# A change to a kernel

A Trainium2 kernel in raw Bass. Each change is traced through the code before it is run; then its result is given, and at the end why.

## The inputs

The reference program's inputs, by name, type and shape:

~~~text
x: float32 [16, 64, 512]
ctx_4096: float32 [16, 128, 512]
L0_xattn_Wq: float32 [512, 4096]
L0_xattn_Wk: float32 [512, 512]
L0_xattn_Wv: float32 [512, 512]
L0_xattn_Wo: float32 [4096, 512]
L0_attn_wq: float32 [512, 512]
L0_attn_wk: float32 [512, 512]
L0_attn_wv: float32 [512, 512]
L0_attn_wo: float32 [512, 512]
L0_ffn_router_weight: float32 [64, 512]
L0_ffn_router_bias: float32 [64]
L0_ffn_expert_bias: float32 [64, 512]
~~~

## The kernel

This version passes the check below. Parts that the changes do not touch are left out, as marked.

~~~python
from contextlib import ExitStack
import concourse.bass as bass
from concourse import mybir
import numpy as np
F32 = mybir.dt.float32
F32R = mybir.dt.float32r
ALU = mybir.AluOpType
ACT = mybir.ActivationFunctionType
AX = mybir.AxisListType
P = 128
D = 512
KT = D // P
B, NL, NC = 16, 64, 128
NK = NL + NC
TT = B * NL // P
HK, G, HD = 4, 8, 128
XS = float(HD) ** -0.5
SD = 16
E = 64
KV = 2 * NK + 3 * HD
EPS = 1e-5
PASSES = ((0, 0), (0, 1), (1, 0))
# ... lines 23 to 33 left out
def latents(seq):
    return seq[:, :, NC:NC + P]
def stage_keys_values(nc, env):
    ctx = ExitStack()
    with ctx:
        def sb(name, shape, dt=F32):
            return ctx.enter_context(nc.sbuf_tensor(name, shape, dt))
        def ps(name):
            return ctx.enter_context(nc.psum_tensor(name, [P, 512], F32))
        def sem(name):
            return ctx.enter_context(nc.semaphore(name))
        x1, xnT, ident = env["x1"], env["xnT"], env["ident"]
# ... lines 46 to 84 left out
        def _(sp):
            def load(t, i):
                wait_pos(sp, xn_ready, t - 1)
                sp.dma_start(x1[:, bass.ds(t, 1), :], env["x"][bass.ds(t, 1)].rearrange("t p d -> p t d"))\
                    .then_inc(x_in[i], 16)
                wait_pos(sp, ctx_low, t - 1)
                sp.dma_start(ctx_f[i][:], env["ctxT"][bass.ds(t, 1)].rearrange("t p c -> p (t c)")
                             .rearrange("p (k b n) -> p k b n", k=KT, b=2)).then_inc(ctx_in[i], 16)
            def store(t, i):
                wait_apart(sp, k_out, HK * (t + 1))
                sp.wait_ge(v_out, 3 * (t + 1))
                sp.dma_start(env["kv_dram"][bass.ds(t, 1)].rearrange("t p c -> p (t c)"),
                             kv[i][:].rearrange("p h c -> p (h c)")).then_inc(kv_stored[i], 16)
            load(0, 0)
            sp.dma_start(wv_f[:], env["wv"].rearrange("(k p) n -> p k n", p=P)).then_inc(w_in[1], 16)
            sp.dma_start(wk_f[:], env["wk"].rearrange("(k p) n -> p k n", p=P)).then_inc(w_in[0], 16)
            load(1, 1)
            with sp.Fori(0, TT // 2 - 1) as tb:
                for i in range(2):
                    load(2 * tb + 2 + i, i)
                    store(2 * tb + i, i)
            for i in range(2):
                store(TT - 2 + i, i)
            for i in range(2):
                sp.wait_ge(kv_stored[i], 16 * (TT // 2))
        @block.gpsimd
        def _(pool):
            pool.memset(ident[:], 0.0).then_inc(ident_ready, 1)
            pool.wait_ge(ident_ready, 1)
            pool.affine_select(out=ident[:], in_=ident[:], compare_op=ALU.not_equal, fill=1.0, base=0,
                               pattern=[[-1, P]], channel_multiplier=1).then_inc(ident_ready, 1)
            pool.memset(minus_half[:], -0.5).then_inc(ident_ready, 1)
            def inverse_deviation(t, i):
                wait_apart(pool, ln_steps, 2 * t + 2)
                pool.tensor_scalar(var[:, i, :], mv[:, i, 1:2], EPS, None, ALU.add).then_inc(var_ready, 1)
                pool.wait_ge(var_ready, t + 1)
                pool.tensor_tensor(rstd[:, i, :], var[:, i, :], minus_half[:], ALU.pow).then_inc(rstd_ready, 1)
            def keep_latents(t, i):
                pool.wait_ge(lat_low, t + 1)
                for n in range(2):
                    last = pool.tensor_copy(xnT[n][:, :, bass.ds(t * P, P)], latents(seq[i][n]).bitcast(F32))
                last.then_inc(lat_kept, 1)
            pool.wait_ge(ident_ready, 3)
            inverse_deviation(0, 0)
            inverse_deviation(1, 1)
            with pool.Fori(0, TT // 2 - 1) as tb:
                for i in range(2):
                    inverse_deviation(2 * tb + 2 + i, i)
                    keep_latents(2 * tb + i, i)
            keep_latents(TT - 2, 0)
            keep_latents(TT - 1, 1)
        @block.scalar
        def _(act):
            def split_ctx(tb, i):
                t = 2 * tb + i
                act.wait_ge(ctx_in[i], 16 * (tb + 1))
                wait_pos(act, v_ps, 3 * (t - 1))
                act.activation(contexts(seq[i][0]), ctx_f[i][:], ACT.Copy).then_inc(ctx_high, 1)
            def split_latents(tb, i):
                t = 2 * tb + i
                act.wait_ge(xnT_ps, t + 1)
                wait_pos(act, lat_kept, t - 1)
                act.activation(latents(seq[i][0]), ps_t[:].rearrange("p (k n) -> p k n", k=KT),
                               ACT.Copy).then_inc(lat_high, 1)
            def values_out(tb, i):
                t = 2 * tb + i
                wait_pos(act, kv_stored[i], 16 * tb)
                for c in range(3):
                    act.wait_ge(v_ps, 3 * t + c + 1)
                    act.activation(kv[i][:, :, 2 * NK + c * HD:2 * NK + (c + 1) * HD],
                                   ps_v[c][:].rearrange("p (h d) -> p h d", h=HK), ACT.Copy).then_inc(v_out, 1)
            split_ctx(0, 0)
            for n, (f, w) in enumerate(((wv_f, wv), (wk_f, wk))):
                act.wait_ge(w_in[1 - n], 16)
                act.activation(w[0][:], f[:], ACT.Copy).then_inc(w_high, 1)
            split_latents(0, 0)
            split_ctx(0, 1)
            def two_tiles(tb):
                for i in range(2):
                    values_out(tb, i)
                    split_latents(tb + i, 1 - i)
                    split_ctx(tb + 1, i)
            two_tiles(0)
            with act.Fori(1, TT // 2 - 1) as tb:
                two_tiles(tb)
            values_out(TT // 2 - 1, 0)
            split_latents(TT // 2 - 1, 1)
            values_out(TT // 2 - 1, 1)
# ... lines 173 to 209 left out
            def two_tiles(tb):
                for i in range(2):
                    keys_out(tb, i)
                    split_latents(tb + i, 1 - i)
                    layernorm(tb + 1, i)
                    split_ctx(tb + 1, i)
# ... lines 216 to 222 left out
        def _(pe):
            def transposes(t, i):
                pe.wait_ge(xn_ready, t + 1)
                wait_pos(pe, lat_low, t)
                for k in range(KT):
                    last = pe.transpose(ps_t[:, k * P:(k + 1) * P], xn[:, i, k * P:(k + 1) * P], ident[:])
                last.then_inc(xnT_ps, 1)
            def value(t, i, c):
                wait_pos(pe, v_out, 3 * (t - 1) + c + 1)
                n = 0
                for a, b in PASSES:
                    for k in range(KT):
                        last = pe.matmul(ps_v[c][:], seq[i][a][:, k, (0, 2 * P, P)[c]:][:, 0:P], wv[b][:, k, :], start=(n == 0), stop=(n == 3 * KT - 1))
                        n += 1
                last.then_inc(v_ps, 1)
            def keys(t, i, h):
                wait_pos(pe, k_out, HK * t + h - 1)
                n = 0
                for a, b in PASSES:
                    for k in range(KT):
                        last = pe.matmul(ps_k[h % 2][:, 0:2 * NK], wk[a][:, k, h * HD:(h + 1) * HD],
                                         seq[i][b][:, k, :], start=(n == 0), stop=(n == 3 * KT - 1))
                        n += 1
                last.then_inc(k_ps, 1)
            def step(t, i, first=False, last=False):
                pe.wait_ge(ctx_low, t + 1)
                if first:
                    pe.wait_ge(w_low, 1)
                value(t, i, 0)
                if not last:
                    transposes(t + 1, 1 - i)
                value(t, i, 1)
                if first:
                    pe.wait_ge(w_low, 2)
                pe.wait_ge(lat_low, t + 1)
                for h in range(HK):
                    keys(t, i, h)
                value(t, i, 2)
            pe.wait_ge(ident_ready, 2)
            transposes(0, 0)
            step(0, 0, first=True)
            step(1, 1)
            with pe.Fori(1, TT // 2 - 1) as tb:
                for i in range(2):
                    step(2 * tb + i, i)
            step(TT - 2, 0)
            step(TT - 1, 1, last=True)
def stage_cross_attention(nc, env):
    ctx = ExitStack()
    with ctx:
        def sb(name, shape, dt=F32):
            return ctx.enter_context(nc.sbuf_tensor(name, shape, dt))
        def ps(name):
            return ctx.enter_context(nc.psum_tensor(name, [P, 512], F32))
        def sem(name):
            return ctx.enter_context(nc.semaphore(name))
        HALF = TT // 2
        HT = HALF * P
        STEPS = HK * B
        BODIES = STEPS // 4
        VO = 2 * NK
        WO_RING = G + 4
        x1, xnT, ident = env["x1"], env["xnT"], env["ident"]
# ... lines 286 to 326 left out
        def _(sp):
            def load_wq(c, i):
                wait_pos(sp, wq_low, c - 1)
                row = (c // (2 * G)) * G + c % G
                sp.dma_start(wq_f[:, i], env["wq"][bass.ds(row, 1)].rearrange("r p (k d) -> p (r k) d", k=KT))\
                    .then_inc(wq_in[i], 16)
            def load_kv(pair, i):
                wait_pos(sp, kv_low, pair - 1)
                t, h = pair % TT, pair // TT
                sp.dma_start(kv_f[:, i, :], env["kv_dram"][bass.ds(t, 1), :, bass.ds(h * KV, KV)]
                             .rearrange("t p c -> p (t c)")).then_inc(kv_in[i], 16)
            load_wq(0, 0)
            load_wq(1, 1)
            load_kv(0, 0)
            load_kv(1, 1)
            for c in range(2, G + 2):
                load_wq(c, c % 2)
            def body(bi, more_wq=4, more_kv=2):
                for k in range(4):
                    if k < more_wq:
                        load_wq(4 * bi + k + G + 2, k % 2)
                    if k % 2 and k // 2 < more_kv:
                        load_kv(2 * bi + 2 + k // 2, k // 2)
            with sp.Fori(0, BODIES - 3) as bi:
                body(bi)
            body(BODIES - 3, more_wq=2)
            body(BODIES - 2, more_wq=0)
        @block.gpsimd
        def _(pool):
            def load_wo(w, i):
                wait_pos(pool, wo_low, w - 1)
                pool.dma_start(wo_f[:, i, :], env["wo"][bass.ds(w * HD, HD), :]).then_inc(wo_in[i], 16)
            def split_wo(w, i):
                pool.wait_ge(wo_in[i], 16 * (w // 2 + 1))
                old = w - WO_RING
                wait_apart(pool, y_head, (old // G * TT + TT - 1) * G + old % G + 1)
                place = bass.ds(w % WO_RING, 1)
                pool.tensor_copy(wo[0][:, place, :], wo_f[:, i:i + 1, :]).then_inc(wo_high, 1)
                wait_apart(pool, wo_high, w + 1)
                pool.tensor_tensor(wo[1][:, place, :], wo_f[:, i:i + 1, :], wo[0][:, place, :].bitcast(F32),
                                   ALU.subtract).then_inc(wo_low, 1)
            load_wo(0, 0)
            load_wo(1, 1)
            for w in range(WO_RING):
                split_wo(w, w % 2)
                load_wo(w + 2, w % 2)
            with pool.Fori(WO_RING // 2, HK * G // 2 - 1) as half:
                for i in range(2):
                    split_wo(2 * half + i, i)
                    load_wo(2 * half + i + 2, i)
            for i in range(2):
                split_wo(HK * G - 2 + i, i)
        def step_queries(bi, k):
            return q_all[:, bass.ds((bi // 2) % 2, 1), :, bass.ds((bi % 2) * 4 * NL + k * NL, NL)]\
                .rearrange("p a g t -> p (a g) t")
        def before(bi, k):
            return (bi, k - 1) if k else (bi - 1, 3)
        def after(bi, k):
# ... lines 385 to 459 left out
        def _(dve):
# ... lines 461 to 464 left out
            def low_kv(pair, i):
                dve.wait_ge(kv_high, pair + 1)
                dve.tensor_tensor(kv[1][:, i, :], kv_f[:, i, :], kv[0][:, i, :].bitcast(F32), ALU.subtract)\
                    .then_inc(kv_low, 1)
            def low_q(bi, k):
                dve.wait_ge(q_high, 4 * bi + k + 1)
                dve.tensor_tensor(q[1][:, k % 2], step_queries(bi, k), q[0][:, k % 2].bitcast(F32), ALU.subtract)\
                    .then_inc(q_low, 1)
# ... lines 473 to 479 left out
            def normalise(bi, k):
# ... lines 481 to 487 left out
                last.then_inc(probs_ready, 1)
            def low_probs(bi, k):
                n, rows = 4 * bi + k, slice(k % 2 * NL, k % 2 * NL + NL)
                dve.wait_ge(pT_high, 2 * n + 1)
                dve.tensor_tensor(pT_ctx[1][:], ps_tc[:], pT_ctx[0][:].bitcast(F32), ALU.subtract).then_inc(pT_low, 1)
                dve.wait_ge(pT_high, 2 * n + 2)
                dve.tensor_tensor(pT_lat[1][rows, :], ps_tl[rows, :], pT_lat[0][rows, :].bitcast(F32), ALU.subtract)\
                    .then_inc(pT_low, 1)
            def add_output(pair):
                dve.wait_ge(y_head, (pair + 1) * G)
                xt = x1[:, bass.ds(pair % TT, 1), :].rearrange("p t d -> p (t d)")
                dve.tensor_tensor(xt, ps_y[:], xt, ALU.add).then_inc(x_added, 1)
            def low_out(bi, k):
                dve.wait_ge(oT_high, 4 * bi + k + 1)
                cols = slice(k % 2 * NL, (k % 2 + 1) * NL)
                dve.tensor_tensor(oT[1][:, k // 2, :, cols], ps_o[:].rearrange("p (g t) -> p g t", g=G),
                                  oT[0][:, k // 2, :, cols].bitcast(F32), ALU.subtract).then_inc(oT_low, 1)
# ... lines 505 to 536 left out
        def _(pe):
# ... lines 538 to 541 left out
            def queries(c, i, half):
                pe.wait_ge(wq_low, c + 1)
                wait_pos(pe, q_out, c - 1)
                product(ps_q[i][:], [(wq[a][:, i, t, :], xnT[b][:, t, bass.ds(half * HT, HT)])
                                     for a, b in PASSES for t in range(KT)]).then_inc(q_ps, 1)
            def scores(bi, k):
                n, pair = 4 * bi + k, 2 * bi + k // 2
                keys = slice(k % 2 * NK, (k % 2 + 1) * NK)
                if k % 2 == 0:
                    pe.wait_ge(kv_low, pair + 1)
                pe.wait_ge(q_low, n + 1)
                for j in range(4):
                    if j % 2 == 0:
                        wait_pos(pe, exp_done, 4 * (n - 1) + j + 2)
                    last = product(ps_s[j // 2][:, (j % 2) * NK:(j % 2 + 1) * NK],
                                   [(q[a][:, k % 2, 2 * j:2 * j + 2, :].rearrange("p g t -> p (g t)"),
                                     kv[b][:, k // 2, keys]) for a, b in PASSES])
                    if j % 2:
                        last.then_inc(s_ps, 1)
            def transposes(bi, k):
# ... lines 562 to 574 left out
                last.then_inc(pT_ps, 1)
            def output_product(pair, i, heads):
                if 0 in heads:
                    pe.wait_ge(oT_low, 2 * (pair + 1))
                    wait_pos(pe, x_added, pair)
                for g in heads:
                    w = pair // TT * G + g
                    pe.wait_ge(wo_low, w + 1)
                    for n, (a, b) in enumerate(PASSES):
                        last = pe.matmul(ps_y[:], oT[a][:, i, g, :], wo[b][:, bass.ds(w % WO_RING, 1), :]
                                         .rearrange("p w d -> p (w d)"), start=(g == 0 and n == 0),
                                         stop=(g == G - 1 and n == 2))
                    last.then_inc(y_head, 1)
# ... lines 588 to 621 left out
            body(BODIES - 1, next_queries=False, last=True)
            output_product(STEPS // 2 - 1, 1, range(G))
def stage_self_attention(nc, env):
    ctx = ExitStack()
    with ctx:
        def sb(name, shape, dt=F32):
            return ctx.enter_context(nc.sbuf_tensor(name, shape, dt))
        def ps(name):
            return ctx.enter_context(nc.psum_tensor(name, [P, 512], F32))
        def sem(name):
            return ctx.enter_context(nc.semaphore(name))
        x1, ident, minus_half = env["x1"], env["ident"], env["minus_half"]
# ... lines 634 to 655 left out
        ps_t = ps("c_ps_t")
        ps_p = [ps(f"c_ps_p{i}") for i in range(2)]
        ps_s = [ps(f"c_ps_s{i}") for i in range(2)]
        ps_pt = ps("c_ps_pt")
# ... lines 660 to 668 left out
        xT_ps, xT_high, xT_low = sem("c_xT_ps"), sem("c_xT_high"), sem("c_xT_low")
        kp_ps, qp_ps, vp_ps = sem("kp_ps"), sem("qp_ps"), sem("vp_ps")
        k_turned, q_turned = sem("k_turned"), sem("q_turned")
        k_rot, q_rot = sem("k_rot"), sem("q_rot")
        kT_ps, kT_high, kT_low = sem("c_kT_ps"), sem("c_kT_high"), sem("c_kT_low")
        qT_ps, qz_high, qz_low = sem("c_qT_ps"), sem("c_qz_high"), sem("c_qz_low")
        kblk_ready = sem("kblk_ready")
        v_out = sem("v_out_c")
        v_swapped = sem("v_swapped")
# ... lines 678 to 683 left out
        o_ps, oT_high, oT_low = sem("c_o_ps"), sem("c_oT_high"), sem("c_oT_low")
        y_ps, x_added = sem("c_y_ps"), sem("c_x_added")
        block = ctx.enter_context(nc.Block())
        def tile(t):
            return x1[:, bass.ds(t, 1), :].rearrange("p t d -> p (t d)")
        def is_last(t):
            return isinstance(t, int) and t == TT - 1
        def has_two_after(t):
            return not isinstance(t, int) or t < TT - 2
        def run(eng, slot):
            def two_tiles(tb):
                for i in range(2):
                    for o in range(4):
                        slot(2 * tb + i, i, o)
            two_tiles(0)
            with eng.Fori(1, TT // 2 - 1) as tb:
                two_tiles(tb)
            two_tiles(TT // 2 - 1)
        def value_block(i, j, h):
            rows = slice(h * NL, (h + 1) * NL)
            src = (v_f if j == h else v_swap)[rows, :]
            def heads(a):
                return a.rearrange("p (g h d) -> p g h d", h=2, d=SD)[:, :, h, :]
            return [heads(vz[i][p][rows, j, :]) for p in range(2)], heads(src)
        def own_columns(a):
            return a[:].rearrange("p o j (c n) -> p o (j c) n", c=2)[:, :, 0:4:3, :]
        def batches(a):
            return a[:].rearrange("p (o j n) -> p o j n", o=4, j=2)
        def output_block(o, q):
            rows = slice(32 * q, 32 * q + 32)
            return rows, ps_o[o % 2][rows, :].rearrange("p (j q n) -> p j q n", j=2, q=4)[:, :, q, :]
        @block.sync
        def _(sp):
            for n in names:
                sp.dma_start(w_f[n][:], env["c_w" + n].rearrange("(k p) n -> p k n", p=P)).then_inc(w_in[n], 16)
            for i, (dst, src) in enumerate(((cos, "cos"), (sin, "sin"), (bmask, "bmask"), (cmask_f, "cmask"))):
                sp.dma_start(dst[:], env[src]).then_inc(table_in[i], 16)
            def swap(t):
                sp.wait_ge(v_out, t + 1)
                wait_pos(sp, vz_low, t)
                for h in range(2):
                    sp.dma_start(v_swap[h * NL:(h + 1) * NL, :], v_f[(1 - h) * NL:(2 - h) * NL, :])\
                        .then_inc(v_swapped, 16)
            swap(0)
            with sp.Fori(1, TT) as t:
                swap(t)
        @block.gpsimd
        def _(pool):
            def inverse_deviation(t):
                wait_apart(pool, stats_ready, 2 * t + 2)
                pool.tensor_scalar(var[:], mv[:, 1:2], EPS, None, ALU.add).then_inc(var_ready, 1)
                pool.wait_ge(var_ready, t + 1)
                pool.tensor_tensor(rstd[:], var[:], minus_half[:], ALU.pow).then_inc(rstd_ready, 1)
            def rotate(t, n, turned, rot):
                pool.wait_ge(turned, t + 1)
                pool.tensor_tensor(rot_a[n][:], rot_a[n][:], rot_b[n][:], ALU.add).then_inc(rot, 1)
            def spread_keys(t, s):
                pool.wait_ge(kT_low, t + 1)
                wait_pos(pool, s_ps, 2 * (2 * t + s - 1))
                for p in range(2):
                    k = kT[p][:, 2 * s:2 * s + 2, :].rearrange("p a (j n) -> p (a j) n", j=2).bitcast(F32)
                    last = pool.tensor_tensor(kblk[s][p][:], k.unsqueeze(2).broadcast_to([P, 4, 4, NL]),
                                              bmask[:].unsqueeze(1).unsqueeze(3).broadcast_to([P, 4, 4, NL]), ALU.mult)
                last.then_inc(kblk_ready, 1)
            def low_values(t, i):
                pool.wait_ge(vz_high, t + 1)
                for h in range(2):
                    if h:
                        pool.wait_ge(kblk_ready, 2 * t + 1)
                        pool.wait_ge(vz_even, t + 1)
                    for j in range(2):
                        dst, src = value_block(i, j, h)
                        last = pool.tensor_tensor(dst[1], src, dst[0].bitcast(F32), ALU.subtract)
                    last.then_inc(vz_low if h else vz_even, 1)
                pool.wait_ge(vz_low, t + 1)
            for i in range(2):
                for p in range(2):
                    pool.memset(qz[i][p][:].bitcast(F32), 0.0)
                    last = pool.memset(vz[i][p][:].bitcast(F32), 0.0)
            last.then_inc(zeroed, 1)
            inverse_deviation(0)
            inverse_deviation(1)
            pool.wait_ge(table_in[2], 16)
            rotate(0, "k", k_turned, k_rot)
            rotate(0, "q", q_turned, q_rot)
            spread_keys(0, 0)
            low_values(0, 0)
            spread_keys(0, 1)
            def slot(t, i, o):
                if is_last(t):
                    return
                if o == 0:
                    rotate(t + 1, "k", k_turned, k_rot)
                if o == 1:
                    rotate(t + 1, "q", q_turned, q_rot)
                    if has_two_after(t):
                        inverse_deviation(t + 2)
                if o == 2:
                    spread_keys(t + 1, 0)
                if o == 3:
                    low_values(t + 1, 1 - i)
                    spread_keys(t + 1, 1)
            run(pool, slot)
        @block.scalar
        def _(act):
            def copy(out, in_):
                return act.activation(out, in_, ACT.Copy)
            def split_w(n):
                act.wait_ge(w_in[n], 16)
                copy(w[n][0][:], w_f[n][:]).then_inc(w_high, 1)
            def high_x(t):
                act.wait_ge(xT_ps, t + 1)
                wait_pos(act, vp_ps, t)
                copy(xT[0][:].rearrange("p k n -> p (k n)"), ps_t[:]).then_inc(xT_high, 1)
            def high_k(t):
                act.wait_ge(kT_ps, t + 1)
                wait_pos(act, kblk_ready, 2 * t)
                copy(kT[0][:].rearrange("p k n -> p (k n)"), ps_t[:]).then_inc(kT_high, 1)
            def high_q(t, i):
                act.wait_ge(qT_ps, t + 1)
                wait_pos(act, s_ps, 4 * (t - 1))
                copy(own_columns(qz[i][0]), batches(ps_t)).then_inc(qz_high, 1)
            def values_out(t):
                act.wait_ge(vp_ps, t + 1)
                wait_pos(act, vz_low, t)
                copy(v_f[:], ps_p[0][:]).then_inc(v_out, 1)
            def high_values(t, i):
                act.wait_ge(v_swapped, 32 * (t + 1))
                wait_pos(act, o_ps, 4 * (t - 1))
                for j in range(2):
                    for h in range(2):
                        dst, src = value_block(i, j, h)
                        last = copy(dst[0], src)
                last.then_inc(vz_high, 1)
            def exponential(m, b):
                act.wait_ge(sub_done, m + 1)
                act.activation(probs[b][:], probs[b][:], ACT.Exp, scale=float(SD) ** -0.5).then_inc(exp_done, 1)
            def high_probs(m):
                act.wait_ge(pT_ps, m + 1)
                wait_pos(act, o_ps, m)
                copy(pT[0][:].rearrange("p k n -> p (k n)"), ps_pt[:]).then_inc(pT_high, 1)
            def high_out(t, i, o):
                m = 4 * t + o
                act.wait_ge(o_ps, m + 1)
                if o == 0:
                    wait_pos(act, y_ps, t - 1)
                for q in range(4):
                    rows, src = output_block(o, q)
                    last = copy(oT[0][rows, i, o, :].rearrange("p (j n) -> p j n", j=2), src)
                last.then_inc(oT_high, 1)
            split_w("k")
            split_w("q")
            high_x(0)
            act.wait_ge(table_in[3], 16)
            copy(cmask[:], cmask_f[:])
            copy(ident_r[:], ident[:]).then_inc(tables, 1)
            split_w("v")
            act.wait_ge(zeroed, 1)
            high_k(0)
            high_q(0, 0)
            split_w("o")
            values_out(0)
            high_x(1)
            high_values(0, 0)
            exponential(0, 0)
            def slot(t, i, o):
                m = 4 * t + o
                if not (is_last(t) and o == 3):
                    exponential(m + 1, (o + 1) % 2)
                if o == 2 and not is_last(t):
                    high_q(t + 1, 1 - i)
                high_probs(m)
                if o == 1 and not is_last(t):
                    high_k(t + 1)
                if o == 2 and not is_last(t):
                    values_out(t + 1)
                if o == 3 and has_two_after(t):
                    high_x(t + 2)
                high_out(t, i, o)
                if o == 3 and not is_last(t):
                    high_values(t + 1, 1 - i)
            run(act, slot)
        @block.vector
        def _(dve):
            def sub(out, a, b):
                return dve.tensor_tensor(out, a, b.bitcast(F32), ALU.subtract)
            def low_w(n):
                dve.wait_ge(w_high, names.index(n) + 1)
                sub(w[n][1][:], w_f[n][:], w[n][0][:]).then_inc(w_low, 1)
            def statistics(t):
                wait_pos(dve, xn_ready, t)
                dve.bn_stats(stats[:], tile(t)).then_inc(stats_ready, 1)
                wait_apart(dve, stats_ready, 2 * t + 1)
                dve.bn_aggr(mv[:], stats[:]).then_inc(stats_ready, 1)
            def normalised(t):
                dve.wait_ge(rstd_ready, t + 1)
                wait_pos(dve, xT_ps, t)
                dve.tensor_scalar(xn[:], tile(t), mv[:, 0:1], rstd[:], ALU.subtract, ALU.mult).then_inc(xn_ready, 1)
            def flat(a):
                return a[:].rearrange("p k n -> p (k n)")
            def low_x(t):
                dve.wait_ge(xT_high, t + 1)
                sub(flat(xT[1]), ps_t[:], flat(xT[0])).then_inc(xT_low, 1)
            def turn(t, n, proj, bank, turned, rot_T):
                dve.wait_ge(proj, t + 1)
                wait_pos(dve, rot_T, t)
                heads = "p (h d) -> p h d"
                dve.tensor_tensor(rot_a[n][:].rearrange(heads, d=SD), bank[:].rearrange(heads, d=SD),
                                  cos[:].unsqueeze(1).broadcast_to([P, D // SD, SD]), ALU.mult)
                pairs = "p (h c e) -> p h c e"
                for e in range(2):
                    last = dve.tensor_tensor(
                        rot_b[n][:].rearrange(pairs, c=SD // 2, e=2)[:, :, :, e],
                        bank[:].rearrange(pairs, c=SD // 2, e=2)[:, :, :, 1 - e],
                        sin[:].rearrange("p (c e) -> p c e", e=2)[:, :, e].unsqueeze(1)
                        .broadcast_to([P, D // SD, SD // 2]), ALU.mult)
                last.then_inc(turned, 1)
            def low_k(t):
                dve.wait_ge(kT_high, t + 1)
                sub(flat(kT[1]), ps_t[:], flat(kT[0])).then_inc(kT_low, 1)
            def low_q(t, i):
                dve.wait_ge(qz_high, t + 1)
                sub(own_columns(qz[i][1]), batches(ps_t), own_columns(qz[i][0])).then_inc(qz_low, 1)
            def per_head(a, b):
                return a[:, b, :].unsqueeze(2).broadcast_to([P, 8, NL])
            def heads(a):
                return a[:].rearrange("p (h n) -> p h n", h=8)
            def subtract_max(m, b):
                dve.wait_ge(s_ps, m + 1)
                dve.tensor_reduce(nmax[:, b, :], heads(ps_s[b]), AX.X, ALU.max, negate=True).then_inc(max_ready, 1)
                dve.wait_ge(max_ready, m + 1)
                wait_pos(dve, pT_ps, m - 1)
                dve.tensor_tensor(heads(probs[b]), heads(ps_s[b]), per_head(nmax, b), ALU.add).then_inc(sub_done, 1)
            def divide_by_sum(m, b):
                dve.wait_ge(exp_done, m + 1)
                dve.tensor_reduce(psum_p[:, b, :], heads(probs[b]), AX.X, ALU.add).then_inc(sum_ready, 1)
                dve.wait_ge(sum_ready, m + 1)
                dve.reciprocal(rsum[:, b, :], psum_p[:, b, :]).then_inc(rsum_ready, 1)
                dve.wait_ge(rsum_ready, m + 1)
                dve.tensor_tensor(heads(probs[b]), heads(probs[b]), per_head(rsum, b), ALU.mult)\
                    .then_inc(probs_ready, 1)
            def low_probs(m):
                dve.wait_ge(pT_high, m + 1)
                sub(flat(pT[1]), ps_pt[:], flat(pT[0])).then_inc(pT_low, 1)
            def low_out(t, i, o):
                m = 4 * t + o
                dve.wait_ge(oT_high, m + 1)
                for q in range(4):
                    rows, src = output_block(o, q)
                    dst = [oT[p][rows, i, o, :].rearrange("p (j n) -> p j n", j=2) for p in range(2)]
                    last = sub(dst[1], src, dst[0])
                last.then_inc(oT_low, 1)
            def add_output(t):
                dve.wait_ge(y_ps, t + 1)
                dve.tensor_tensor(tile(t), ps_p[1][:], tile(t), ALU.add).then_inc(x_added, 1)
            statistics(0)
            normalised(0)
            statistics(1)
            low_w("k")
            low_x(0)
            low_w("q")
            normalised(1)
            for i in range(2):
                dve.wait_ge(table_in[i], 16)
            turn(0, "k", kp_ps, ps_p[0], k_turned, kT_ps)
            low_w("v")
            turn(0, "q", qp_ps, ps_p[1], q_turned, qT_ps)
            dve.wait_ge(zeroed, 1)
            low_k(0)
            low_q(0, 0)
            low_w("o")
            low_x(1)
            subtract_max(0, 0)
            divide_by_sum(0, 0)
            def slot(t, i, o):
                m = 4 * t + o
                last, more = is_last(t) and o == 3, not is_last(t)
                if not last:
                    subtract_max(m + 1, (o + 1) % 2)
                if o == 1 and has_two_after(t):
                    statistics(t + 2)
                if o == 2 and more:
                    low_q(t + 1, 1 - i)
                if not last:
                    divide_by_sum(m + 1, (o + 1) % 2)
                if o == 0 and more:
                    turn(t + 1, "k", kp_ps, ps_p[0], k_turned, kT_ps)
                low_probs(m)
                if o == 1 and more:
                    turn(t + 1, "q", qp_ps, ps_p[1], q_turned, qT_ps)
                    low_k(t + 1)
                if o == 2 and has_two_after(t):
                    normalised(t + 2)
                if o == 3:
                    if not (isinstance(t, int) and t == 0):
                        add_output(t - 1)
                    if has_two_after(t):
                        low_x(t + 2)
                low_out(t, i, o)
            run(dve, slot)
            add_output(TT - 1)
        @block.tensor
        def _(pe):
            def turn_tile(src, done):
                for k in range(KT):
                    last = pe.transpose(ps_t[:, k * P:(k + 1) * P], src[:, k * P:(k + 1) * P], ident[:])
                last.then_inc(done, 1)
            def project(n, bank, done):
                ops = [(a, b, k) for a, b in PASSES for k in range(KT)]
                for c, (a, b, k) in enumerate(ops):
                    last = pe.matmul(bank[:], xT[a][:, k, :], w[n][b][:, k, :], start=(c == 0),
                                     stop=(c == len(ops) - 1))
                last.then_inc(done, 1)
            def x_turned(t):
                pe.wait_ge(xn_ready, t + 1)
                wait_pos(pe, qz_low, t)
                turn_tile(xn, xT_ps)
            def k_project(t):
                pe.wait_ge(xT_low, t + 1)
                wait_pos(pe, v_out, t)
                project("k", ps_p[0], kp_ps)
            def q_project(t):
                wait_pos(pe, x_added, t - 2)
                project("q", ps_p[1], qp_ps)
            def v_project(t):
                pe.wait_ge(k_turned, t + 1)
                project("v", ps_p[0], vp_ps)
            def k_turn(t):
                pe.wait_ge(k_rot, t + 1)
                pe.wait_ge(xT_low, t + 1)
                turn_tile(rot_a["k"], kT_ps)
            def q_turn(t):
                pe.wait_ge(q_rot, t + 1)
                pe.wait_ge(kT_low, t + 1)
                turn_tile(rot_a["q"], qT_ps)
            def scores(t, i, o):
                m, s, b = 4 * t + o, o // 2, o % 2
                rows = slice(b * NL, (b + 1) * NL)
                if o % 2 == 0:
                    pe.wait_ge(kblk_ready, 2 * t + s + 1)
                if o == 0:
                    pe.wait_ge(qz_low, t + 1)
                wait_pos(pe, sub_done, m - 1)
                pe.matmul(ps_s[b][:], ident_r[:], cmask[:], start=True, stop=False, skip_group_check=True)
                ops = [(x, j, p, r) for x in range(2) for j in range(2) for p, r in PASSES]
                for c, (x, j, p, r) in enumerate(ops):
                    last = pe.matmul(ps_s[b][:, x * 256:(x + 1) * 256], qz[i][p][rows, 2 * s + x, j, :],
                                     kblk[s][r][rows, 2 * x + j, :, :].rearrange("p h n -> p (h n)"), start=False,
                                     stop=(c == len(ops) - 1), skip_group_check=True)
                last.then_inc(s_ps, 1)
            def probs_turned(m, b):
                pe.wait_ge(probs_ready, m + 1)
                wait_pos(pe, pT_low, m)
                for q in range(4):
                    last = pe.transpose(ps_pt[:, q * P:(q + 1) * P], probs[b][:, q * P:(q + 1) * P], ident[:])
                last.then_inc(pT_ps, 1)
            def outputs(t, i, o):
# ... lines 1041 to 1049 left out
                last.then_inc(o_ps, 1)
            def output_product(t, i):
                pe.wait_ge(oT_low, 4 * (t + 1))
                if isinstance(t, int) and t + 3 > TT:
                    pe.wait_ge(x_added, t)
                else:
                    pe.wait_ge(q_turned, t + 3)
                for c, (a, b, k) in enumerate([(a, b, k) for a, b in PASSES for k in range(4)]):
                    last = pe.matmul(ps_p[1][:], oT[a][:, i, k, :], w["o"][b][:, k, :], start=(c == 0), stop=(c == 11))
                last.then_inc(y_ps, 1)
            x_turned(0)
            pe.wait_ge(w_low, 1)
            k_project(0)
            pe.wait_ge(w_low, 2)
            q_project(0)
            k_turn(0)
            pe.wait_ge(w_low, 3)
            v_project(0)
            q_turn(0)
            x_turned(1)
            pe.wait_ge(tables, 1)
            scores(0, 0, 0)
            pe.wait_ge(w_low, 4)
            def slot(t, i, o):
                last, more = is_last(t) and o == 3, not is_last(t)
                if not last:
                    scores(t + (o + 1) // 4, (i + (o + 1) // 4) % 2, (o + 1) % 4)
                if o == 0 and more:
                    k_project(t + 1)
                if o == 1 and more:
                    q_project(t + 1)
                if o == 2 and more:
                    q_turn(t + 1)
                    v_project(t + 1)
                if o == 3 and not (isinstance(t, int) and t == 0):
                    output_product(t - 1, 1 - i)
                probs_turned(4 * t + o, o % 2)
                if o == 1 and more:
                    k_turn(t + 1)
                if o == 3 and has_two_after(t):
                    x_turned(t + 2)
                outputs(t, i, o)
            run(pe, slot)
            output_product(TT - 1, 1)
def stage_experts(nc, env):
    ctx = ExitStack()
    with ctx:
        def sb(name, shape, dt=F32):
            return ctx.enter_context(nc.sbuf_tensor(name, shape, dt))
        def ps(name):
            return ctx.enter_context(nc.psum_tensor(name, [P, 512], F32))
        def sem(name):
            return ctx.enter_context(nc.semaphore(name))
        x1, ident, minus_half = env["x1"], env["ident"], env["minus_half"]
        rw_f = sb("rw_f", [P, KT, E])
        rw = [sb(f"rw_{p}", [P, KT, E], F32R) for p in "hl"]
        eb_f = sb("eb_f", [E, D])
        eb = [sb(f"eb_{p}", [E, D], F32R) for p in "hl"]
        rbias = sb("rbias", [P, E])
# ... lines 1109 to 1134 left out
        def run(eng, slot):
            def two_tiles(tb):
                for i in range(2):
                    slot(2 * tb + i, i)
            two_tiles(0)
            with eng.Fori(1, TT // 2 - 1) as tb:
                two_tiles(tb)
            two_tiles(TT // 2 - 1)
        def exists(t):
            return not isinstance(t, int) or t < TT
        @block.sync
        def _(sp):
            sp.dma_start(rw_f[:], env["router_wT"].rearrange("(k p) e -> p k e", p=P)).then_inc(w_in[0], 16)
            sp.dma_start(eb_f[:], env["expert_bias"]).then_inc(w_in[1], 16)
            sp.dma_start(rbias[:], env["router_bias"].unsqueeze(0).broadcast_to([P, E])).then_inc(w_in[2], 16)
            def store(t, i):
                sp.wait_ge(y_ready, t + 1)
                sp.dma_start(env["out"][bass.ds(t, 1)].rearrange("t p d -> p (t d)"), y[:, i, :])\
                    .then_inc(stored[i], 16)
            run(sp, store)
            for i in range(2):
                sp.wait_ge(stored[i], 16 * (TT // 2))
        @block.gpsimd
        def _(pool):
            def inverse_deviation(t):
                wait_apart(pool, stats_ready, 2 * t + 2)
                pool.tensor_scalar(var[:], mv[:, 1:2], EPS, None, ALU.add).then_inc(var_ready, 1)
                pool.wait_ge(var_ready, t + 1)
                pool.tensor_tensor(rstd[:], var[:], minus_half[:], ALU.pow).then_inc(rstd_ready, 1)
            inverse_deviation(0)
            with pool.Fori(1, TT) as t:
                inverse_deviation(t)
        @block.scalar
        def _(act):
            def copy(out, in_):
                return act.activation(out, in_, ACT.Copy)
            def high_x(t):
                act.wait_ge(xT_ps, t + 1)
                wait_pos(act, l_ps, t)
                copy(xT[0][:].rearrange("p k n -> p (k n)"), ps_t[:]).then_inc(xT_high, 1)
            act.wait_ge(w_in[0], 16)
            copy(rw[0][:], rw_f[:]).then_inc(w_high, 1)
            act.wait_ge(w_in[1], 16)
            copy(eb[0][:], eb_f[:]).then_inc(w_high, 1)
            high_x(0)
            def slot(t, i):
                act.wait_ge(steps, 7 * t + 2)
                act.activation(probs[:], logits[:], ACT.Exp, bias=nmax[:], accum_out=psum_p[:]).then_inc(exp_done, 1)
                if exists(t + 1):
                    high_x(t + 1)
                act.wait_ge(wT_ps, t + 1)
                wait_pos(act, y_ps, t)
                copy(wT[0][:], ps_w[0:E, 0:P]).then_inc(wT_high, 1)
            run(act, slot)
        @block.vector
        def _(dve):
            def sub(out, a, b):
                return dve.tensor_tensor(out, a, b.bitcast(F32), ALU.subtract)
            def statistics(t):
                wait_pos(dve, xn_ready, t)
                dve.bn_stats(stats[:], tile(t)).then_inc(stats_ready, 1)
                wait_apart(dve, stats_ready, 2 * t + 1)
                dve.bn_aggr(mv[:], stats[:]).then_inc(stats_ready, 1)
            def normalised(t, i):
                dve.wait_ge(rstd_ready, t + 1)
                wait_pos(dve, y_part, t - 1)
                dve.tensor_scalar(xn[:, i, :], tile(t), mv[:, 0:1], rstd[:], ALU.subtract, ALU.mult)\
                    .then_inc(xn_ready, 1)
            def low_x(t):
                dve.wait_ge(xT_high, t + 1)
                sub(xT[1][:].rearrange("p k n -> p (k n)"), ps_t[:], xT[0][:].rearrange("p k n -> p (k n)"))\
                    .then_inc(xT_low, 1)
            statistics(0)
            normalised(0, 0)
            statistics(1)
            dve.wait_ge(w_high, 1)
            sub(rw[1][:], rw_f[:], rw[0][:]).then_inc(w_low, 1)
            low_x(0)
            normalised(1, 1)
            dve.wait_ge(w_high, 2)
            sub(eb[1][:], eb_f[:], eb[0][:]).then_inc(w_low, 1)
            dve.wait_ge(w_in[2], 16)
            def slot(t, i):
                def step(n, instruction):
                    instruction.then_inc(steps, 1)
                    wait_apart(dve, steps, 7 * t + n)
                dve.wait_ge(l_ps, t + 1)
                wait_pos(dve, exp_done, t)
                step(1, dve.tensor_tensor(logits[:], ps_l[:, 0:E], rbias[:], ALU.add))
                dve.tensor_reduce(nmax[:], logits[:], AX.X, ALU.max, negate=True).then_inc(steps, 1)
                if exists(t + 2):
                    statistics(t + 2)
                dve.wait_ge(exp_done, t + 1)
                step(3, dve.reciprocal(rsum[:], psum_p[:]))
                step(4, dve.tensor_scalar(probs[:], probs[:], rsum[:], None, ALU.mult))
                step(5, dve.max(top[:], probs[:]))
                step(6, dve.match_replace(rest[:], top[:], probs[:], 0.0))
                wait_pos(dve, wT_ps, t)
                dve.tensor_tensor(chosen[:], probs[:], rest[:], ALU.subtract).then_inc(chosen_ready, 1)
                step(7, dve.tensor_reduce(wsum[:], top[:], AX.X, ALU.add))
                if exists(t + 1):
                    low_x(t + 1)
                wait_pos(dve, stored[i], 16 * (t // 2))
                dve.scalar_tensor_tensor(y[:, i, :], xn[:, i, :], wsum[:], tile(t), ALU.mult, ALU.add)\
                    .then_inc(y_part, 1)
                dve.wait_ge(wT_high, t + 1)
                sub(wT[1][:], ps_w[0:E, 0:P], wT[0][:]).then_inc(wT_low, 1)
                if exists(t + 2):
                    normalised(t + 2, i)
                dve.wait_ge(y_ps, t + 1)
                dve.wait_ge(y_part, t + 1)
                dve.tensor_tensor(y[:, i, :], y[:, i, :], ps_y[:], ALU.add).then_inc(y_ready, 1)
            run(dve, slot)
        @block.tensor
        def _(pe):
            def x_turned(t, i):
                pe.wait_ge(xn_ready, t + 1)
                wait_pos(pe, xT_low, t)
                for k in range(KT):
                    last = pe.transpose(ps_t[:, k * P:(k + 1) * P], xn[:, i, k * P:(k + 1) * P], ident[:])
                last.then_inc(xT_ps, 1)
            def router(t):
                pe.wait_ge(xT_low, t + 1)
                wait_pos(pe, steps, 7 * (t - 1) + 1)
                for c, (a, b, k) in enumerate([(a, b, k) for a, b in PASSES for k in range(KT)]):
                    last = pe.matmul(ps_l[:, 0:E], xT[a][:, k, :], rw[b][:, k, :], start=(c == 0), stop=(c == 11))
                last.then_inc(l_ps, 1)
            x_turned(0, 0)
            pe.wait_ge(w_low, 1)
            router(0)
            pe.wait_ge(w_low, 2)
            def slot(t, i):
                if exists(t + 1):
                    x_turned(t + 1, 1 - i)
                wait_apart(pe, chosen_ready, t + 1)
                wait_pos(pe, wT_low, t)
                pe.transpose(ps_w[0:E, 0:P], chosen[:], ident[:]).then_inc(wT_ps, 1)
                if exists(t + 1):
                    router(t + 1)
                pe.wait_ge(wT_low, t + 1)
                wait_pos(pe, y_ready, t)
                for c, (a, b) in enumerate(PASSES):
                    last = pe.matmul(ps_y[:], wT[a][:], eb[b][:], start=(c == 0), stop=(c == 2))
                last.then_inc(y_ps, 1)
            run(pe, slot)
def build(nc, **env):
    with ExitStack() as ctx:
        def sb(name, shape, dt=F32):
            return ctx.enter_context(nc.sbuf_tensor(name, shape, dt))
        env["ident"] = sb("ident", [P, P])
        env["minus_half"] = sb("minus_half", [P, 1])
        env["x1"] = sb("x1", [P, TT, D])
        with ExitStack() as latents_kept:
            env["xnT"] = [latents_kept.enter_context(nc.sbuf_tensor(f"xnT_{n}", [P, KT, TT * P], F32R)) for n in "hl"]
# ... lines 1289 to 1292 left out
def kernel(**inputs):
# ... lines 1294 to 1299 left out
    arrays = dict(
# ... lines 1301 to 1308 left out
        sin=np.repeat(np.sin(angle), 2, axis=1) * np.tile(np.array([-1, 1], np.float32), SD // 2),
        bmask=(half[:, None] // SD == np.arange(4)).astype(np.float32),
        cmask=np.tile(np.where(half[:, None] >= np.arange(NL), 0, -1e30).astype(np.float32), (1, 8)),
# ... lines 1312 to 1314 left out
    env = {n: nc.dram_tensor(f"in_{n}", v.shape, mybir.dt.from_np(v.dtype), kind="ExternalInput").ap()
           for n, v in arrays.items()}
    env["kv_dram"] = nc.dram_tensor("kv_dram", (TT, P, HK * KV), F32, kind="Internal").ap()
    env["out"] = nc.dram_tensor("out", (TT, P, D), F32, kind="ExternalOutput").ap()
# ... lines 1319 to 1322 left out
~~~

## The check

Each version is built for the chip and then run in the instruction-level simulator with its race detector on. The run must end, and the outputs must be finite and agree with the reference within bounds. A version can fail by a data race, a semaphore race, a deadlock, NaN or inf, wrong values, a read of memory that it has not written, or a refusal by the build. The simulator fills memory that was never written with NaN and refuses most reads of bytes that still belong to an earlier tile.

## Change 1, to the kernel above

~~~diff
--- before.py
+++ after.py
@@ -699,6 +699,8 @@
             with eng.Fori(1, TT // 2 - 1) as tb:
                 two_tiles(tb)
             two_tiles(TT // 2 - 1)
+        def before(t, i, o):
+            return (t, i, o - 1) if o else (t - 1, 1 - i, 3)
         def value_block(i, j, h):
             rows = slice(h * NL, (h + 1) * NL)
             src = (v_f if j == h else v_swap)[rows, :]
@@ -749,7 +751,7 @@
                 pool.wait_ge(vz_high, t + 1)
                 for h in range(2):
                     if h:
-                        pool.wait_ge(kblk_ready, 2 * t + 1)
+                        pool.wait_ge(kblk_ready, 2 * t + 2)
                         pool.wait_ge(vz_even, t + 1)
                     for j in range(2):
                         dst, src = value_block(i, j, h)
@@ -767,22 +769,22 @@
             rotate(0, "k", k_turned, k_rot)
             rotate(0, "q", q_turned, q_rot)
             spread_keys(0, 0)
+            spread_keys(0, 1)
             low_values(0, 0)
-            spread_keys(0, 1)
             def slot(t, i, o):
                 if is_last(t):
                     return
                 if o == 0:
                     rotate(t + 1, "k", k_turned, k_rot)
+                    if has_two_after(t):
+                        inverse_deviation(t + 2)
                 if o == 1:
                     rotate(t + 1, "q", q_turned, q_rot)
-                    if has_two_after(t):
-                        inverse_deviation(t + 2)
+                    spread_keys(t + 1, 0)
                 if o == 2:
-                    spread_keys(t + 1, 0)
+                    spread_keys(t + 1, 1)
                 if o == 3:
                     low_values(t + 1, 1 - i)
-                    spread_keys(t + 1, 1)
             run(pool, slot)
         @block.scalar
         def _(act):
@@ -844,25 +846,29 @@
             split_w("o")
             values_out(0)
             high_x(1)
+            exponential(0, 0)
+            exponential(1, 1)
             high_values(0, 0)
-            exponential(0, 0)
             def slot(t, i, o):
                 m = 4 * t + o
-                if not (is_last(t) and o == 3):
-                    exponential(m + 1, (o + 1) % 2)
-                if o == 2 and not is_last(t):
+                more = not is_last(t)
+                high_probs(m)
+                if o == 2 and more:
+                    values_out(t + 1)
+                if o == 3 and more:
+                    high_values(t + 1, 1 - i)
+                if not (isinstance(m, int) and m == 0):
+                    high_out(*before(t, i, o))
+                if o == 1 and more:
                     high_q(t + 1, 1 - i)
-                high_probs(m)
-                if o == 1 and not is_last(t):
+                if o == 2 and has_two_after(t):
+                    high_x(t + 2)
+                if more or o < 2:
+                    exponential(m + 2, o % 2)
+                if o == 0 and more:
                     high_k(t + 1)
-                if o == 2 and not is_last(t):
-                    values_out(t + 1)
-                if o == 3 and has_two_after(t):
-                    high_x(t + 2)
-                high_out(t, i, o)
-                if o == 3 and not is_last(t):
-                    high_values(t + 1, 1 - i)
             run(act, slot)
+            high_out(TT - 1, 1, 3)
         @block.vector
         def _(dve):
             def sub(out, a, b):
@@ -954,33 +960,37 @@
             low_w("o")
             low_x(1)
             subtract_max(0, 0)
+            subtract_max(1, 1)
             divide_by_sum(0, 0)
+            turn(1, "k", kp_ps, ps_p[0], k_turned, kT_ps)
             def slot(t, i, o):
                 m = 4 * t + o
-                last, more = is_last(t) and o == 3, not is_last(t)
-                if not last:
-                    subtract_max(m + 1, (o + 1) % 2)
+                more = not is_last(t)
+                if o == 1 and more:
+                    low_k(t + 1)
+                if more or o < 3:
+                    divide_by_sum(m + 1, (o + 1) % 2)
+                low_probs(m)
+                if not (isinstance(m, int) and m == 0):
+                    low_out(*before(t, i, o))
+                if o == 3 and not (isinstance(t, int) and t == 0):
+                    add_output(t - 1)
+                if more or o < 2:
+                    subtract_max(m + 2, o % 2)
+                if o == 0 and has_two_after(t):
+                    statistics(t + 2)
+                if o == 0 and more:
+                    turn(t + 1, "q", qp_ps, ps_p[1], q_turned, qT_ps)
+                if o == 1 and more:
+                    low_q(t + 1, 1 - i)
                 if o == 1 and has_two_after(t):
-                    statistics(t + 2)
-                if o == 2 and more:
-                    low_q(t + 1, 1 - i)
-                if not last:
-                    divide_by_sum(m + 1, (o + 1) % 2)
-                if o == 0 and more:
-                    turn(t + 1, "k", kp_ps, ps_p[0], k_turned, kT_ps)
-                low_probs(m)
-                if o == 1 and more:
-                    turn(t + 1, "q", qp_ps, ps_p[1], q_turned, qT_ps)
-                    low_k(t + 1)
+                    normalised(t + 2)
                 if o == 2 and has_two_after(t):
-                    normalised(t + 2)
-                if o == 3:
-                    if not (isinstance(t, int) and t == 0):
-                        add_output(t - 1)
-                    if has_two_after(t):
-                        low_x(t + 2)
-                low_out(t, i, o)
+                    low_x(t + 2)
+                if o == 3 and has_two_after(t):
+                    turn(t + 2, "k", kp_ps, ps_p[0], k_turned, kT_ps)
             run(dve, slot)
+            low_out(TT - 1, 1, 3)
             add_output(TT - 1)
         @block.tensor
         def _(pe):
@@ -1069,25 +1079,29 @@
             x_turned(1)
             pe.wait_ge(tables, 1)
             scores(0, 0, 0)
+            scores(0, 0, 1)
+            k_project(1)
             pe.wait_ge(w_low, 4)
             def slot(t, i, o):
-                last, more = is_last(t) and o == 3, not is_last(t)
-                if not last:
-                    scores(t + (o + 1) // 4, (i + (o + 1) // 4) % 2, (o + 1) % 4)
+                more = not is_last(t)
+                probs_turned(4 * t + o, o % 2)
+                if o < 2:
+                    scores(t, i, o + 2)
+                elif more:
+                    scores(t + 1, 1 - i, o - 2)
                 if o == 0 and more:
-                    k_project(t + 1)
+                    q_project(t + 1)
+                    k_turn(t + 1)
                 if o == 1 and more:
-                    q_project(t + 1)
-                if o == 2 and more:
                     q_turn(t + 1)
                     v_project(t + 1)
-                if o == 3 and not (isinstance(t, int) and t == 0):
-                    output_product(t - 1, 1 - i)
-                probs_turned(4 * t + o, o % 2)
-                if o == 1 and more:
-                    k_turn(t + 1)
+                if o == 2:
+                    if has_two_after(t):
+                        x_turned(t + 2)
+                    if not (isinstance(t, int) and t == 0):
+                        output_product(t - 1, 1 - i)
                 if o == 3 and has_two_after(t):
-                    x_turned(t + 2)
+                    k_project(t + 2)
                 outputs(t, i, o)
             run(pe, slot)
             output_product(TT - 1, 1)
~~~

### Trace

1. The hunks, in order.
 - `before(t, i, o)`: new helper giving the preceding slot's indices.
 - `low_values`: its `kblk_ready` wait goes from 2t+1 to 2t+2.
 - Pool: both `spread_keys` now come before `low_values`. In the slots, `inverse_deviation` moves to o=0 and the spreads to o=1 and o=2. Touches `kblk`, `kT`, `vz`, `mv`, `rstd`.
 - Scalar: `exponential` runs two steps ahead, `high_out` one slot late, and `high_q`, `high_k`, `high_x`, `values_out` and `high_values` move. Touches `probs`, `oT`, `qz`, `kT`, `xT`, `v_f`, `ps_t`, `ps_o`.
 - Vector: `subtract_max` two ahead, `low_out` one late, `turn` k a tile earlier, the rest reordered. Touches `ps_s`, `ps_p`, `rot_a`, `rot_b`, `nmax`.
 - PE: `probs_turned` first, `scores` two ahead, `k_project` a tile earlier, `output_product` and `x_turned` at o=2. No new buffer, shape or operand.

2. TT = 16·64/128 = 8. `run` uses static t = 0,1, Fori t = 2..5, static t = 6,7. With m = 4t+o, `scores(m+2)` is emitted for o<2 always and otherwise if `more`; with the prologue's m=0,1 that gives m = 0..31 once each. `exponential` and `subtract_max` use the same bounds. `divide_by_sum` runs 0 in the prologue, then m+1 up to 31. `high_out` and `low_out` skip m=0, then do m-1, with 31 after `run`. The call `before(t, i, 0)` gives (t-1, 1-i, 3), so 4(t-1)+3 = m-1. `k_project` and `turn` k run 0 and 1 in the prologue and t+2 at o=3 for t = 0..5, ending at 7. Every count is complete.

3. Banks `ps_s[b]`: can `scores(m+2)` overwrite unread scores? It waits for `sub_done` ≥ m+1, so the subtract of m, which shares the bank, is done. At m=0 that is 1, from the prologue. For `probs[b]`, `subtract_max(m+2)` waits `pT_ps` ≥ m+1, the turn of m; that turn waits `probs_ready`, set after exp and divide. `nmax` alternates with b, and its rewrite for m+2 waits `s_ps` ≥ m+3, which scores(m+2) sets only after its own wait for `sub_done` ≥ m+1. `probs[b]` is closed by `wait_pos(dve, pT_ps, m - 1)`.

4. Bank `ps_t` now carries k_turn(t+1) at (t,0), q_turn(t+1) at (t,1), x_turned(t+2) at (t,2). Their waits are `xT_low` ≥ t+2, `kT_low` ≥ t+2 and `qz_low` ≥ t+2, each set after the second reader of the previous contents. The two readers are serial too, since `low_k` waits `kT_high` (likewise x and q). The Trainium skill's PSUM page says two engines on one bank and quadrant collide, reads included; these waits keep them apart.

5. Bank `ps_p[0]`: k_project(t+2) at (t,3) follows v_project(t+1) at (t,1). It waits `v_out` ≥ t+2, which is values_out(t+1) at ACT (t,2). v_project(t+1) waits `k_turned` ≥ t+2, from DVE (t-1,3). In the prologue, k_project(1) needs `v_out` 1 and `xT_low` 2; both `values_out(0)` and `low_x(1)` precede the score work on their engines.

6. Bank `ps_p[1]`: the order is q_project(t+1) at (t,0), output_product(t-1) at (t,2), q_project(t+2) at (t+1,0). output_product(t-1) waits `q_turned` ≥ t+2, exactly the turn of q(t+1). q_project(t+2) waits `x_added` ≥ t, which is add_output(t-1). Last trips: output_product(5) waits `q_turned` 8, (6) waits `x_added` 6, (7) waits `x_added` 7. The shared bank stays ordered.

7. `xT`: high_x(t+2) at (t,2) waits `vp_ps` ≥ t+2, the last projection of t+1; q_project(t+1) and k_project(t+1) are earlier on PE. `rot_a["k"]`: turn(t+2) waits `kT_ps` ≥ t+2, so k_turn(t+1) has read it, and `k_rot` before that ended the Pool's read of `rot_b`. `xn`: normalised(t+2) waits `xT_ps` ≥ t+2. `mv` and `rstd`: statistics(t+2) waits `xn_ready` ≥ t+2, so normalised(t+1) is through with both.

8. `kblk`: spread_keys(t+1,0) waits `s_ps` ≥ 4t+2, the two readers of `kblk[0]` in tile t. spread_keys(t+1,1) waits 4t+4. scores(4t+4) at (t,2) waits `kblk_ready` ≥ 2t+3, and scores(4t+6) waits 2t+4. high_k(t+1) waits `kblk_ready` ≥ 2t+2, both spreads of t. `qz`: high_q(t+1) waits `s_ps` ≥ 4t, all scores of t-1, the same parity.
 Could the Pool's changed wait block itself? Before low_values(0), both spreads have been issued, giving 2 = 2·0+2; before low_values(t+1), the spread at (t,2) gives 2t+4. It is reachable.

9. `v_f`: values_out(t+1) at (t,2) waits `vz_low` ≥ t+1, after the swap and all reads of v(t). high_values(t+1) waits `v_swapped` 32(t+2) and `o_ps` ≥ 4t, so `vz` of that parity is free. `oT`: high_out(t,i,0), now at (t,1), waits `y_ps` ≥ t-1; output_product(t-2) is at PE (t-1,2). output_product(t-1) at (t,2) needs `oT_low` 4t, and DVE (t,0) does low_out(4t-1).

10. The body of `outputs` is left out, so its waits cannot be quoted. Does the delay of `low_out` strand `ps_o`, if its only guard were through `pT_low`? low_probs(m) in DVE slot m follows low_out(m-2) of slot m-1, so even that indirect order survives. Nor does low_out(m-1) need outputs(m).

11. Deadlock walk, slot (t,0): PE turns probs 4t (divide done in the previous slot), scores 4t+2, q_project, k_turn (`k_rot` t+2 from Pool, fed by DVE (t-1,3)). ACT does high_probs, high_out, exp(4t+2), high_k; DVE's low_probs, low_out and subtract_max(4t+2) need only items ahead of them.
 Slot (t,1): DVE starts with low_k, whose `kT_high` ends ACT (t,0). Pool rotates q (`q_turned` from DVE (t,0)), PE does q_turn, then ACT high_q after high_out(4t), then DVE low_q. exp(4t+3) needs subtract_max(4t+3), which precedes low_q, so no loop forms.
 Slot (t,2): scores(4t+4) needs `qz_low` t+2 from (t,1) and the spread from Pool (t,1). x_turned needs normalised from DVE (t,1); high_x and low_x follow it.
 Slot (t,3): k_project needs `xT_low` t+3 and `v_out` t+2, both from (t,2), then turn k. add_output(t-1) needs `y_ps` t from PE (t,2).
 All edges point backwards.

12. Prologue: Pool issues spread 0 and spread 1, then waits `vz_high`; ACT reaches high_values(0) after exp(1), which needs scores(0,0,1), and that needs only `kblk_ready` 1. No cycle. In the tail, PE's output_product(7) waits `oT_low` 32, met by the final `low_out(TT - 1, 1, 3)`, which precedes `add_output(TT - 1)`.

13. Adjacent `kblk_ready` increments come from one engine's queue, which the Trainium skill's PSUM page calls strict FIFO for GpSimd. `wait_apart` and `wait_pos` are left out, but their arguments match the counts. No second engine increments any of these semaphores.

14. Nothing found fails. The riskiest new access is k_project(t+2) writing `ps_p[0]` a whole tile earlier; `wait_pos(pe, v_out, t)` closes it. What remains is the unseen body of `outputs`. The forecast is a pass.

Verdict before the run: it passes the check (chance of passing: 88 in 100).

### Result

The version passed the check.

## Why change 1 passed

A near version failed with a data race:

~~~text
RaceCondition: Single-core race (core 0)
READ(x1) without proper synchronization with prior op WRITE(x1) which is DVE instruction #1330, but this READ is only synchronized with DVE instructions through #1325.
Prior Instruction I-5564 : DVE TensorTensor wait:S[c_y_ps]>=7 out=[dt.float32@x1_set+3072:[[4096, 128], [1, 512]]] in=[dt.float32@c_ps_p1_set:[[512, 128], [1, 512]], dt.float32@x1_set+3072:[[4096, 128], [1, 512]]] op=AluOpType.add  update:S[c_x_added]++1
[cut]
~~~

From that version to this one:

~~~diff
--- before.py
+++ after.py
@@ -992,5 +992,4 @@
             run(dve, slot)
             low_out(TT - 1, 1, 3)
-            add_output(TT - 2)
             add_output(TT - 1)
         @block.tensor
~~~

Each tile of `x1` must receive its projected output once. The slots call `add_output(t - 1)` at `o == 3` for t = 1 to 7, which covers tiles 0 to 6; `add_output(TT - 1)` in the tail adds tile 7. That gives eight additions for eight tiles. Delaying `low_out` puts `low_out(TT - 1, 1, 3)` into the tail, where this count is easiest to spoil.

The near version also called `add_output(TT - 2)` there, so tile 6 was added twice. The message fits: offset 3072 is 6·512, and the wait is `c_y_ps` at 7. The prior write I-5564, #1330, is the slot's addition; the cut message does not name the reader, but it is likely the repeated call.

The numbers agree: if #1325 is the last `low_probs`, four `low_out` subtractions follow, then #1330. `oT_high` vouches only through that `low_probs`, and `c_y_ps` at 7 orders only DVE work ahead of #1330 (`output_product(6)` waits `oT_low` 28 and `x_added` 6).

The rule, which the message and the Trainium skill's VectorE page bear out, is that on VectorE a read after a write needs a wait or an explicit drain. That page also measured one intervening op as removing the hazard, and four stand between here. The second addition would still give tile 6 a wrong value (not run). In this version the remaining call reads tile 7.

On a chip. No chip run of this version is shown, and a pass in the simulator leaves that open.

The trace in hindsight. Steps 3 to 9 carry the pass: banks, `kblk`, `qz` and `oT` all recount correctly. Step 6 checks `ps_p[1]` through `x_added`, but no step counts the additions to `x1`, the near version's fault.

Step 2's "Every count is complete" holds for the code but says more than the step checked. It counted scores, exponentials, maxima, divisions, outputs and the k chain only; `add_output` was omitted (0 to 6 in slots, 7 in the tail).

Step 12 is false: "that needs only `kblk_ready` 1". `scores(0, 0, 1)` queues behind `scores(0, 0, 0)`, after waits for `tables` and `qz_low` 1; still no cycle.

Steps 1 and 14 are false on distance: `k_project` and `turn` k of tile t+1 move from slot (t,0) to slot (t-1,3), which is one slot earlier and not a tile.

Step 10 rested on the left-out `outputs`, step 13 on left-out wait helpers. The run settles both doubts in the simulator.

To carry over. When a software pipeline is re-staggered and work moves into the tail after the loop, count each read-modify-write call per tile across slots and tail, and check that no tile is updated twice without a wait on the earlier update.
